# A change to a kernel

A Trainium2 kernel in raw Bass. Each change is traced through the code before it is run; then its result is given, and at the end why.

## The inputs

From the reference program:

~~~python
kernel_name = 'mk_vit_tower_d2_tok_img256_r4_281842'
~~~

The reference program's inputs, by name, type and shape:

~~~text
x: float32 [16, 64, 128, 64]
L0_tok_W: float32 [64, 1152]
L0_attn_qkv_w: float32 [192, 64]
L0_attn_qkv_b: float32 [192]
L0_attn_proj_w: float32 [64, 64]
L0_attn_proj_b: float32 [64]
L0_attn_bias_table: float32 [104]
L0_ffn_route_id: int32 [64]
L0_ffn_Wi: float32 [128, 64]
L0_ffn_bi: float32 [128]
L0_ffn_Wr: float32 [2, 16, 128, 128]
L0_ffn_br: float32 [2, 16, 128]
L0_ffn_Ws: float32 [2, 1, 128, 128]
L0_ffn_bs: float32 [2, 1, 128]
L0_ffn_Wo: float32 [64, 128]
L0_ffn_bo: float32 [64]
L1_attn_qkv_w: float32 [192, 64]
L1_attn_proj_w: float32 [64, 64]
L1_attn_proj_b: float32 [64]
L1_ffn_Wg: float32 [64, 8]
L1_ffn_bg: float32 [8]
L1_ffn_W1: float32 [8, 64, 128]
L1_ffn_b1: float32 [8, 128]
L1_ffn_W2: float32 [8, 128, 64]
L1_ffn_b2: float32 [8, 64]
~~~

## The kernel

This version passes the check below. Parts that the changes do not touch are left out, as marked.

~~~python
from contextlib import ExitStack
import concourse.bass as bass
from concourse import mybir
F32 = mybir.dt.float32
BF16 = mybir.dt.bfloat16
I32 = mybir.dt.int32
ALU = mybir.AluOpType
ACT = mybir.ActivationFunctionType
AX = mybir.AxisListType
B, C, T, V_LEN = 16, 64, 128, 64
N_TOK = 1024
P = 128
JT = N_TOK // P
H, HD = 8, 8
HID = 128
E = 8
G = 4
EPS = 1e-5
PARTS = 3
PROD = PARTS * PARTS * HD
WINDOW = 7
K_MAX = 96
K_NAT = 96
K_ALL = K_MAX + PARTS
UNITS = 16
PV_TILES = ((), (-4, -3, -2, -1), (), (), (), (0, 1, 2, 3), (), ())
HEAD_GROUPS = [(0, 1, 2), (3, 4, 5), (6, 7)]
UNIT = [(h, half) for hs in HEAD_GROUPS for half in (0, 1) for h in hs]
ACC_OF, ACC_FIRST, ACC_LAST = {}, set(), {}
_u = 0
for _n, (_hs, _half) in enumerate((hs, half) for hs in HEAD_GROUPS for half in (0, 1)):
    ACC_FIRST.add(_u)
    for _ in _hs:
        ACC_OF[_u] = _n
        _u += 1
    ACC_LAST[_u - 1] = _n
N_ACC = 6
ROWS_H = HD + 1
TILES = 8
RING_USES = TILES + 1
DMA_QK = (PARTS + 1) * PARTS * 16
SIDE_BANKS = {
    "TOKA": (1, 0), "TOKB": (0,), "TOKC": (0,), "TR": (0, 1), "QK": (0, 1), "QV": (0,), "COMB": (0, 1),
    "PROJ": (0,), "H1": (0, 1), "L0": (0, 1), "L1": (0, 1), "WO": (0,), "GATE": (0,), "MT": (0, 1),
    **{f"FW{e}": (0, 1) for e in range(8)}, **{f"FE{e}": (0,) for e in range(9)},
}
class Lin:
    def __init__(self, k, c):
        self.k, self.c = k, c
    def __add__(self, n):
        return Lin(self.k + n.k, self.c + n.c) if isinstance(n, Lin) else Lin(self.k, self.c + n)
    __radd__ = __add__
    def __sub__(self, n):
        return self + (-n)
    def __mul__(self, n):
        return Lin(self.k * n, self.c * n)
    __rmul__ = __mul__
def side_parts(stages):
    for name, b, *more in stages:
        n = 6 if name == "CR" else max(len(SIDE_BANKS.get(name, ())), 1)
        for k in range(n):
            yield (name, b, k, k == n - 1, *more)
def side_schedule(r, f1, f2, f3, first=False):
    at = {(s, t): [] for s in range(2 * UNITS) for t in range(TILES)}
    def put(s, t, name, b, *more, every=2):
        for k, part in enumerate(side_parts([(name, b, *more)])):
            n = TILES * s + t + every * k
            at[n // TILES, n % TILES].append(part)
    def middle_of(b, n):
        for dn, name, *more in ((0, "COMB"), (4, "CR"), (18, "PROJ", 0), (21, "LN1", "a"),
                                (26, "LN2", "a"), (27, "BO"), (35, "TR", "a"), (40, "H1"), (45, "L0"),
                                (51, "L1"), (57, "WO"), (60, "LN1", "1"), (66, "LN2", "1"),
                                (75, "TR", "1"), (81, "QK", 1), (87, "QV", 1)):
            put(0, n + dn, name, b, *more, every=3 if name == "COMB" else 2)
    if first:
        middle_of(r, 4)
        put(9, 0, "HO0", r + 1)
        put(12, 4, "SCR", r, 1)
        put(12, 3, "VC", r, 1, 0)
        put(13, 2, "RL", r, 1, 0)
    else:
        put(0, 2, "SCR", r, 1)
        put(0, 3, "VC", r, 1, 0)
        put(2, 0, "RL", r, 1, 0)
    if f2:
        put(0, 4, "LX", r + 2, 0)
    if f1:
        put(1, 0, "COMB", r - 1, every=3)
        put(1, 4, "CR", r - 1)
        put(3, 3, "PROJ", r - 1, 1)
        put(3, 4, "LN1", r - 1, "m")
        put(4, 1, "LN2", r - 1, "m")
        put(5, 1, "TR", r - 1, "m")
        put(5, 6, "GATE", r - 1)
        put(6, 0, "GT", r - 1)
        put(6, 5, "RANK", r - 1)
        put(7, 3, "MT", r - 1)
        for e in range(E):
            put(8 + e, 3, f"FW{e}", r - 1, every=1)
            put(8 + e, 7, f"FE{e}", r - 1)
        put(8 + E, 3, f"FE{E}", r - 1)
        put(9 + E, 1, "OUT", r - 1)
    if f2:
        put(3, 3, "TOKA", r + 2)
        put(4, 0, "LX", r + 2, 1)
        put(5, 5 if first else 4, "TOKB", r + 2)
        put(10 if first else 6, 4, "TOKC", r + 2)
        put(16, 2, "LN1", r + 2, "0")
        put(17, 2, "LN2", r + 2, "0")
        put(19, 4, "TR", r + 2, "0")
        put(20, 1, "QK", r + 2, 0)
        put(20, 6, "QV", r + 2, 0)
        put(21, 6, "VC", r + 2, 0, UNITS)
        put(21, 7, "SCR", r + 2, 0)
        put(23, 0, "RL", r + 2, 0, UNITS)
        put(29, 0, "HO0", r + 2)
    if f3:
        put(12, 0, "WCL", r + 1)
        put(15, 0, "WCA", r + 1)
        middle_of(r + 1, 17 * TILES + 3)
    put(18, 6, "HO1", r)
    for parts in at.values():
        banks = [SIDE_BANKS[x[0]][x[2]] for x in parts if x[0] in SIDE_BANKS]
        assert len(banks) == len(set(banks)), parts
    return at
def program_phases():
    start = [("TOKA", 0), ("LX", 0, 1), ("TOKB", 0), ("TOKC", 0), ("LN1", 0, "0"),
             ("LN2", 0, "0"), ("TR", 0, "0"), ("QK", 0, 0), ("QV", 0, 0), ("SCR", 0, 0),
             ("VC", 0, 0, 0), ("RL", 0, 0, 0), ("HO0", 0)]
    first = {(s, t): [] for s in range(UNITS) for t in range(TILES)}
    for s, *stages in ((0, ("LX", 1, 0)), (3, ("TOKA", 1), ("LX", 1, 1)), (5, ("TOKB", 1)),
                       (6, ("TOKC", 1)), (7, ("LN1", 1, "0")), (8, ("LN2", 1, "0")),
                       (9, ("TR", 1, "0")), (10, ("QK", 1, 0), ("WCL", 0)), (11, ("QV", 1, 0)),
                       (13, ("SCR", 1, 0), ("WCA", 0))):
        for k, part in enumerate(side_parts(stages)):
            first[s, 2 * k].append(part)
    middle = [("VC", 1, 0, UNITS), ("RL", 1, 0, UNITS)]
    last = side_schedule(B - 1, True, False, False)
    tail = [x for s in range(UNITS, 2 * UNITS) for t in range(TILES) for x in last.pop((s, t))
            if x[0] != "HO1"]
    v_last = UNITS + 2 * UNITS * (B - 1)
    late = [("SCR", B - 1, 1), ("VC", B - 1, 1, v_last), ("RL", B - 1, 1, v_last)]
    for s in last:
        last[s] = [x for x in last[s] if x[0] not in ("SCR", "VC", "RL")]
    end = tail + list(side_parts([("HO1", B - 1)]))
    f1 = side_schedule(B, True, False, False)
    end += [x for s in sorted(f1) for x in f1[s] if x[0] not in ("SCR", "VC", "RL", "HO1")]
    r = Lin(1, 0)
    return [
        ("serial", None, 0, 0, list(side_parts(start))),
        ("units", (0, 0), 0, 0, first),
        ("serial", None, UNITS, 1, list(side_parts(middle))),
        ("pair", 0, UNITS, 1, side_schedule(0, False, True, True, True)),
        ("pair", 1, 3 * UNITS, 1, side_schedule(1, True, True, True)),
        ("loop", r, Lin(2 * UNITS, UNITS), 1, side_schedule(r, True, True, True)),
        ("pair", B - 2, UNITS + 2 * UNITS * (B - 2), 1, side_schedule(B - 2, True, False, True)),
        ("serial", None, v_last, 2, list(side_parts(late))),
        ("units", (1, B - 1), v_last, 2, last),
        ("serial", None, v_last + UNITS, 2, end),
    ]
LOOP_FROM, LOOP_TO = 2, B - 2
def side_counts(side, before):
    found, now = {}, dict(before)
    steps = side if isinstance(side, dict) else {(0, 0): side}
    for s in sorted(steps):
        for n, (name, _, k, is_last, *_) in enumerate(steps[s]):
            found[s, n] = dict(now)
            if is_last:
                now[name] = now.get(name, 0) + 1
            if name in SIDE_BANKS:
                bank = f"bank{SIDE_BANKS[name][k]}"
                now[bank] = now.get(bank, 0) + 1
    return found, now
NAMES = ["LX", "TOKA", "TOKB", "TOKC", "LN1", "LN2", "TR", "QK", "QV", "SCR", "VC", "RL", "HO0", "HO1",
         "COMB", "CR", "PROJ", "BO", "H1", "L0", "L1", "WO", "GATE", "GT", "RANK", "MT", "OUT", "WCL", "WCA",
         "bank0", "bank1"] + [f"{n}{e}" for e in range(9) for n in ("FE", "FW")]
def counted_phases():
    now, out = dict.fromkeys(NAMES, 0), []
    for phase in program_phases():
        side = phase[4]
        if phase[0] == "loop":
            _, after = side_counts(side, dict.fromkeys(NAMES, 0))
            before = {k: Lin(after[k], now[k] - LOOP_FROM * after[k]) for k in NAMES}
            found, _ = side_counts(side, before)
            now = {k: now[k] + (LOOP_TO - LOOP_FROM) * after[k] for k in NAMES}
        else:
            found, now = side_counts(side, now)
        out.append((*phase, found))
    return out
def unit_of(kind, it, s):
    if kind == "units":
        return it[0], it[1], s
    if s < UNITS:
        return 0, it + 1, s
    if s < 2 * UNITS:
        return 1, it, s - UNITS
    return 0, it + 2, s - 2 * UNITS
def tower_kernel(nc, x, w_dft, dft, const, onehot, qk_w, v_w, pw, qk_scale, wi, routed, shared, wo, bo,
                 table, route, wg, w1, b2, w2, out):
    with ExitStack() as ctx:
        def sb(name, shape, dt=F32):
            return ctx.enter_context(nc.sbuf_tensor(name, shape, dt))
        def bank(name):
            return ctx.enter_context(nc.psum_tensor(name, [P, 512], F32))
        def sem(name):
            return ctx.enter_context(nc.semaphore(name))
        QA = [sb(f"q_rows{a}", [K_ALL, H, N_TOK], BF16) for a in (0, 1)]
        KA = [sb(f"k_rows{a}", [K_ALL, H, N_TOK], BF16) for a in (0, 1)]
        VZ = [sb(f"v_padded{a}", [P, JT, H, 32]) for a in (0, 1)]
        prob = sb("prob", [P, TILES, 512])
        mx = sb("tile_max", [P, 2, 4, 2])
        neg_max = sb("neg_max", [P, 2, 4])
        mres = sb("max_residue", [P, 2, 4])
        mpart = sb("max_parts", [P, 2, PARTS, 4], BF16)
        mrow = sb("max_rows", [4 * PARTS, 2, P], BF16)
        acc_sb = sb("acc_sb", [P, 3, N_TOK])
        xt = sb("x_rows", [P, 8, 256])
        xe = sb("x_edge", [P, V_LEN])
        AB = sb("patch_halves", [P, N_TOK])
        h0n, h0c, h1n, h1c = (sb(n, [P, JT, 64]) for n in ("h0n", "h0c", "h1n", "h1c"))
        xc, sq = sb("centred", [P, JT, 64]), sb("squares", [P, JT, 64])
        ln_s = sb("ln_s", [P, 5, JT])
        XT = sb("ln_rows", [P, N_TOK])
        QF = sb("qk_f32", [P, N_TOK])
        PT = sb("qk_parts", [P, PARTS, N_TOK], BF16)
        Vn = sb("v_natural", [P, JT, 64])
        rec = sb("reciprocals", [P, 512])
        OT = sb("attn_rows", [P, N_TOK])
        WC = sb("group_weights", [P, G, 2, HID + 1])
        WS = sb("shared_weights", [P, 2, HID + 1])
        HE = sb("hidden", [P, 2, N_TOK])
# ... lines 232 to 238 left out
        CT = sb("const", [P, n_const])
# ... lines 240 to 246 left out
        WQK = [sb(f"w_qk{a}", [P, P]) for a in (0, 1)]
        WV = [sb(f"w_v{a}", [P, 64]) for a in (0, 1)]
        WP = [sb(f"w_proj{a}", [P, 64]) for a in (0, 1)]
        scl = sb("qk_scale", [P, 1])
        WI = sb("w_in", [P, HID])
        WO = sb("w_out", [P, 64])
        bob = sb("b_out", [P, 64])
        WG = sb("w_gate", [P, E])
# ... lines 255 to 260 left out
        scr = [nc.dram_tensor(f"q_scratch{a}", (PARTS, 64, N_TOK), BF16, kind="Internal").ap()
               for a in (0, 1)]
        scr_k = [nc.dram_tensor(f"k_scratch{a}", (H, PARTS, HD, N_TOK), BF16, kind="Internal").ap()
                 for a in (0, 1)]
        NAT = [bank("nat0"), bank("nat1"), bank("nat2")]
        ST = [bank("st0"), bank("st1")]
        ACC = bank("acc")
        SIDE = [bank("side0"), bank("side1")]
# ... lines 269 to 290 left out
        PHASES = counted_phases()
        block = ctx.enter_context(nc.Block())
        def counter(reg):
            def at(n):
                if isinstance(n, Lin):
                    if n.k:
                        assert n.k * LOOP_FROM + n.c > 0 and n.k > 0, (n.k, n.c)
                        return reg[0] * n.k + n.c
                    n = n.c
                return max(n, 0)
            return at
        def run_phases(eng, reg, body):
            for kind, it, v0, grp, side, found in PHASES:
                if kind == "loop":
                    with eng.Fori(LOOP_FROM, LOOP_TO) as r:
                        reg[0] = r
                        body("pair", it, v0, grp, side, found)
                else:
                    body(kind, it, v0, grp, side, found)
        def boundaries(kind, grp, v0, it):
            steps = UNITS if kind == "units" else 2 * UNITS
            starts = kind == "units" or it == 0 and not isinstance(it, Lin)
            ends = kind == "units" or (not isinstance(it, Lin) and it == B - 2)
            return steps, starts, ends
        def vc_index(a, b):
            if a == 1:
                return 2 * b + 3 if isinstance(b, Lin) or b < B - 1 else 2 * b + 2
            return 2 * b if isinstance(b, Lin) or b > 0 else 1
        N_SET_DMA = [0]
        SET_DVE, SET_POOL = 12, 10
        @block.sync
        def _(eng):
            reg = [None]
            at = counter(reg)
            def alone(_):
                eng.sem_inc(sp_passed, 1)
            n_dma = [0]
            def load(dst, src, done=s_dma):
                eng.dma_start(dst, src).then_inc(done, 16)
                n_dma[0] += 16 if done is s_dma else 0
            def load_x(b, half):
                item = x[b if isinstance(b, int) else reg[0] * b.k + b.c]
                for hh in range(2):
                    eng.dma_start(xt[64 * hh:64 * hh + 64, :, :],
                                  item.rearrange("c (m h j) v -> c m h (j v)", h=2, j=4)
                                  [:, 8 * half:8 * half + 8, hh]).then_inc(x_in, 16)
                if half == 0:
                    for hh in range(2):
                        eng.dma_start(xe[64 * hh:64 * hh + 64, :], item[:, T - 1, :]).then_inc(edge_in, 16)
# ... lines 340 to 372 left out
            def max_dma(kind, it, v0, s):
                a, b, u = unit_of(kind, it, s)
                h, half = UNIT[u]
                eng.dma_start(QA[a][K_MAX:K_ALL, h, half * 512:half * 512 + 512],
                              mrow[:, s % 2, :]).then_inc(maxrow_in[s % 2], 16)
            def side_stage(stage, n, v0):
                name, b, _, _, *more = stage
                if name == "LX":
                    half = more[0]
                    alone(eng.wait_ge(x_used, at(2 * b + half)))
                    load_x(b, half)
                elif name == "SCR":
                    a = more[0]
                    alone(eng.wait_ge(split_p, at(3 * (n["SCR"] + 1))))
                    alone(eng.wait_ge(qk_in[a], at(DMA_QK * b)))
                    eng.dma_start(scr[a].rearrange("i p n -> p i n"), PT[0:64, :, :]).then_inc(scr_out, 16)
                    for j in range(PARTS):
                        eng.dma_start(scr_k[a][:, j], PT[64:P, j, :]).then_inc(scr_out, 16)
                elif name == "RL":
                    a, at_unit = more
                    alone(eng.wait_ge(scr_out, at(16 * (1 + PARTS) * (n["RL"] + 1))))
                    alone(eng.wait_ge(st_ready, at(TILES * (v0 + at_unit))))
                    for i in range(PARTS):
                        rows = slice(PARTS * HD * i, PARTS * HD * (i + 1))
                        for j in range(PARTS):
                            row = PARTS * HD * i + HD * j
                            eng.dma_start(QA[a][row:row + HD, :, :],
                                          scr[a][i, 0:64, :].rearrange("(h d) n -> d h n", d=HD))\
                                .then_inc(qk_in[a], 16)
                        eng.dma_start(KA[a][rows, :, :],
                                      scr_k[a].rearrange("h j d n -> (j d) h n")).then_inc(qk_in[a], 16)
                elif name == "WCL":
                    alone(eng.wait_ge(hid_ready, at(6 * b)))
                    for g in range(G):
                        idx = b * G + g if isinstance(b, int) else reg[0] * (b.k * G) + (b.c * G + g)
                        e = eng.value_load(routes[0:1, bass.ds(idx, 1)], min_val=0, max_val=15)
                        eng.dma_start(WC[:, g, :, :], routed[bass.ds(e, 1)].squeeze(0)).then_inc(wc_in, 16)
                elif name == "OUT":
                    item = b if isinstance(b, int) else reg[0] * b.k + b.c
                    alone(eng.wait_ge(y_add, at(8 * (b + 1))))
                    eng.dma_start(out[item].rearrange("(p j) d -> p j d", j=JT), yacc[:, :, :])\
                        .then_inc(out_dma, 16)
            def body(kind, it, v0, grp, side, found):
                if kind == "serial":
                    for n, stage in enumerate(side):
                        side_stage(stage, found[(0, 0), n], v0 if stage[0] not in ("RL", "VC") else 0)
                    return
                steps, starts, ends = boundaries(kind, grp, v0, it)
                if starts:
                    alone(eng.wait_ge(mrow_ready, at(v0 + 2 + 2 * grp + 1)))
                    max_dma(kind, it, v0, 0)
                for s in range(steps):
                    if not (ends and s + 1 >= steps):
                        alone(eng.wait_ge(mrow_ready, at(v0 + (s + 1) + 2 + 2 * grp + 1)))
                        max_dma(kind, it, v0, s + 1)
                    for t in range(TILES):
                        for n, stage in enumerate(side[s, t]):
                            side_stage(stage, found[(s, t), n], v0)
            run_phases(eng, reg, body)
            alone(eng.wait_ge(out_dma, at(16 * B)))
        @block.tensor
        def _(eng):
            reg = [None]
            at = counter(reg)
            eng.wait_ge(s_dft, 48)
            for part, w in enumerate((acc_sb, HE)):
                wv = w[0:18, 0:2, :].rearrange("f a (o c) -> f a o c", c=64)
                for o in range(32):
# ... lines 441 to 451 left out
            def side_bank(n, k, use=0, passed=None):
                eng.wait_ge(side_free[k], at(n[f"bank{k}"] + use))
                if passed is not None:
                    eng.sem_inc(passed, 1)
                return SIDE[k]
            def tok_block(n, dst, cols, rhs):
                for j in range(4):
                    mm = eng.matmul(dst[:, 0:cols], Wf[:, j, :, :].rearrange("p a o -> p (a o)"), rhs(j),
                                    start=(j == 0), stop=(j == 3))
                return mm
            def side_stage(stage, n):
                name, b, k, is_last, *more = stage
                if name in ("TOKA", "TOKB"):
                    half = name == "TOKB"
# ... lines 466 to 475 left out
                    mm.then_inc(side_full[0], 1)
                elif name == "TOKC":
                    eng.wait_ge(ab_ready, at(3 * (b + 1)))
                    bk = side_bank(n, 0)
# ... lines 480 to 559 left out
                elif name.startswith("FE"):
                    e = int(name[2:])
                    if e == 0:
                        eng.wait_ge(mt_ready, at(2 * (b + 1)))
                    else:
                        eng.wait_ge(he_ready, at(16 * b + 2 * e))
                    bk = side_bank(n, 0)
                    for j in range(JT):
                        c = slice(j * P, j * P + P)
                        w, m = (B2[:, :], MTf[:, c]) if e == 0 else (W2[:, e - 1, :], HE[:, (e - 1) % 2, c])
                        mm = eng.matmul(bk[:, j * 64:j * 64 + 64], m, w, start=(j == 0), stop=True,
                                        skip_group_check=True)
# ... lines 572 to 577 left out
            def parts_turn(idx, s, v):
                eng.wait_ge(nat_free, at(idx - len(NAT) + 1))
                eng.matmul(NAT[s[0]][0:4 * PARTS, 0:P], mpart[:, s[1], :, :].rearrange("p i q -> p (i q)"),
                           ident_b[:, :], start=True, stop=True).then_inc(nat_ready, 1)
            def turn_in(v0, grp, s, real, last=False):
                idx = RING_USES * v0 + (RING_USES * s + 2 * grp if not last else RING_USES * (s - 1) + 2 * grp + 1)
                place = (RING_USES * s + 2 * grp if not last else RING_USES * (s - 1) + 2 * grp + 1) % len(NAT)
                if real:
                    eng.wait_ge(parts_ready, at(v0 + s - 1))
                parts_turn(idx, (place, s % 2), None)
            def nat(kind, it, v0, grp, s, k):
                a, b, u = unit_of(kind, it, s)
                h, half = UNIT[u]
                if u == 0 and k == 0:
                    eng.wait_ge(qk_in[a], at(DMA_QK * (b + 1)))
                use = RING_USES * s + 2 * grp + 1 + k
                eng.wait_ge(nat_free, at(RING_USES * v0 + use - len(NAT) + 1))
                c, kh = half * 512 + (k // 2) * P, k % 2
                eng.matmul(NAT[use % len(NAT)][:, :], QA[a][0:K_NAT, h, c:c + P],
                           KA[a][0:K_NAT, h, kh * 512:kh * 512 + 512], start=True, stop=True)\
                    .then_inc(nat_ready, 1)
            def scores(kind, it, v0, s, t):
                a, b, u = unit_of(kind, it, s)
                h, half = UNIT[u]
                if t == 0:
                    if isinstance(v0, Lin):
                        units = Lin(v0.k // 2, v0.c // 2) + s // 2 + 1
                    else:
                        units = v0 // 2 + s // 2 + 1
                    eng.wait_ge(maxrow_in[s % 2], at(16 * units))
                eng.wait_ge(exp_done, at(TILES * (v0 + s) + t - 1))
                eng.matmul(ST[t % 2][:, :], KA[a][0:K_ALL, h, t * P:t * P + P],
                           QA[a][0:K_ALL, h, half * 512:half * 512 + 512], start=True, stop=True)\
                    .then_inc(st_ready, 1)
            def pv(a, b, u, v, si, t):
                h, half = UNIT[u]
                acc = ACC_OF[u]
                if u == 0 and t == 0:
                    eng.wait_ge(vc_done, at(vc_index(a, b)))
                eng.wait_ge(exp_done, at(TILES * v + t + 1))
                if u in ACC_FIRST and t == 0:
                    eng.wait_ge(acc_free, at(N_ACC * si + acc))
# ... lines 620 to 623 left out
                mm.then_inc(pv_done, 1)
            def body(kind, it, v0, grp, side, found):
                if kind == "serial":
                    for n, stage in enumerate(side):
                        side_stage(stage, found[(0, 0), n])
                    return
                steps, starts, ends = boundaries(kind, grp, v0, it)
                si0 = Lin(v0.k // UNITS, v0.c // UNITS) if isinstance(v0, Lin) else v0 // UNITS
                if starts:
                    for s in range(3):
                        turn_in(v0, grp, s, s == 2)
                        for k in range(TILES):
                            nat(kind, it, v0, grp, s, k)
                def pv_at(s, t):
                    if s < 0:
                        if not starts:
                            pv(1, it - 1, UNITS - 1, v0 - 1, si0 - 1, t)
                        return
                    a, b, u = unit_of(kind, it, s)
                    pv(a, b, u, v0 + s, si0 + s // UNITS, t)
                for s in range(steps):
                    ahead = s + 3
                    has_nat = not (ends and ahead >= steps)
                    if not (ends and s + 1 >= steps):
                        turn_in(v0, grp, ahead, True, last=(ends and s + 2 == steps))
                    for t in range(TILES):
                        for n, stage in enumerate(side[s, t]):
                            side_stage(stage, found[(s, t), n])
                        if has_nat:
                            nat(kind, it, v0, grp, ahead, t)
                        scores(kind, it, v0, s, t)
                        for tile in PV_TILES[t]:
                            pv_at(s + tile // TILES, tile % TILES)
                if ends:
                    for t in range(PV_TILES[1][0] + TILES, TILES):
                        pv_at(steps - 1, t)
            run_phases(eng, reg, body)
        @block.scalar
        def _(eng):
# ... lines 663 to 667 left out
            def full(n, k, use=0):
                eng.wait_ge(side_full[k], at(n[f"bank{k}"] + use + 1))
                return SIDE[k]
            by_patch = AB[:, :].rearrange("p (j v n) -> p j v n", j=JT, n=2)
            def half_patches(bk, half):
                v = bk[:, :].rearrange("p (m v) -> p m v", m=8)
                eng.activation(by_patch[0:64, :, :, half], v[0:64], ACT.Copy)
                if half == 1:
                    eng.activation(by_patch[64:P, JT - 1, :, 0], v[64:P, 0, :], ACT.Copy)
                return eng.activation(by_patch[64:P, 0:JT - 1, :, half], v[64:P, 1:8, :], ACT.Copy)
            def side_stage(stage, n):
                name, b, k, is_last, *more = stage
                if name == "TOKA" and k == 0:
                    eng.wait_ge(h0n_ready, at(b))
# ... lines 682 to 723 left out
                elif name in ("L0", "L1"):
# ... lines 725 to 728 left out
                    for g in (2 * k, 2 * k + 1):
                        c = (g % 2) * 256
                        dst = HE[:, 1, g * 256:g * 256 + 256].rearrange("p (j q) -> p j q", j=JT) \
                            if ll == 0 else \
                            HE[:, 0, :].rearrange("p (j g q) -> p j g q", j=JT, g=G)[:, :, g, :]
                        ins = eng.activation(dst, bk[:, c:c + 256].rearrange("p (j q) -> p j q", j=JT),
# ... lines 735 to 759 left out
            def acc_out(u, si):
                acc = ACC_LAST[u]
                if acc == 0:
                    eng.wait_ge(tail_d, at(2 * si))
                g, half = acc // 2, acc % 2
                eng.wait_ge(pv_done, at(TILES * (UNITS * si + u + 1)))
                eng.activation(acc_sb[:, g, half * 512:half * 512 + 512], ACC[:, :], ACT.Copy)\
                    .then_inc(acc_free, 1)
            def body(kind, it, v0, grp, side, found):
                if kind == "serial":
                    for n, stage in enumerate(side):
                        side_stage(stage, found[(0, 0), n])
                    return
                steps, starts, ends = boundaries(kind, grp, v0, it)
                si0 = Lin(v0.k // UNITS, v0.c // UNITS) if isinstance(v0, Lin) else v0 // UNITS
                for s in range(steps):
                    for t in range(TILES):
                        m = TILES * (v0 + s) + t
                        eng.wait_ge(st_ready, at(m + 1))
                        eng.wait_ge(pv_done, at(m - TILES + 1))
                        eng.activation(prob[:, t, :], ST[t % 2][:, :], ACT.Exp).then_inc(exp_done, 1)
                        if t == 2:
                            if s > 0 and (s - 1) % UNITS in ACC_LAST:
                                acc_out((s - 1) % UNITS, si0 + (s - 1) // UNITS)
                            elif s == 0 and not starts:
                                acc_out(UNITS - 1, si0 - 1)
                        for n, stage in enumerate(side[s, t]):
                            side_stage(stage, found[(s, t), n])
                if ends:
                    acc_out(UNITS - 1, si0 + (steps - 1) // UNITS)
            run_phases(eng, reg, body)
        @block.vector
        def _(eng):
# ... lines 793 to 795 left out
            def step(ins):
                ins.then_inc(s_dve, 1)
                done[0] += 1
                eng.wait_ge(s_dve, done[0])
# ... lines 800 to 833 left out
            def full(n, k, use=0):
                eng.wait_ge(side_full[k], at(n[f"bank{k}"] + use + 1))
                return SIDE[k]
            def nat3(bk):
                return bk[:, :].rearrange("p (j c) -> p j c", j=JT)
            def side_stage(stage, n):
                name, b, k, is_last, *more = stage
                if name == "TOKC":
                    eng.wait_ge(ho0, at(b))
                    bk = full(n, 0)
# ... lines 844 to 846 left out
                elif name == "LN1":
# ... lines 848 to 852 left out
                    elif more[0] == "1":
                        eng.wait_ge(h1n_ready, at(b + 1))
                    else:
                        eng.wait_ge(hres, at(n["PROJ"]))
                    eng.tensor_reduce(ln_s[:, 0, :], src[:, :, :], AX.X, ALU.add).then_inc(ln_d, 1)
# ... lines 858 to 866 left out
                    eng.sem_inc(xt_used, 1)
                elif name == "CR" and k < 4:
                    c, before = k * P, 2 * n["CR"]
                    if k == 0:
                        eng.wait_ge(side_full[1], at(n["bank1"]))
                        eng.wait_ge(hres, at(n["CR"]))
                        eng.wait_ge(tail_d, at(before))
                    ins = eng.reciprocal(rec[:, c:c + P], SIDE[1][:, c:c + P])
                    if k == 3:
                        ins.then_inc(side_free[1], 1)
                        eng.wait_ge(side_free[1], at(n["bank1"]))
                        eng.sem_inc(tail_d, 1)
                elif name == "CR":
                    hf = k - 4
                    rows = slice(64 * hf, 64 * hf + 64)
                    if hf == 0:
                        eng.wait_ge(tail_d, at(2 * n["CR"] + 1))
                        eng.wait_ge(side_full[0], at(n["bank0"]))
                    ins = eng.tensor_tensor(OT[0:64, hf * 512:hf * 512 + 512], SIDE[0][rows, :],
                                            rec[rows, :], ALU.mult)
                    if is_last:
                        ins.then_inc(side_free[0], 1)
                        eng.wait_ge(side_free[0], at(n["bank0"]))
                        eng.sem_inc(tail_d, 1)
                elif name == "PROJ":
                    h, turn = (h0c, ho0) if more[0] == 0 else (h1c, ho1)
                    eng.wait_ge(turn, at(b + 1))
                    bk = full(n, 0)
                    eng.tensor_tensor(h[:, :, :], nat3(bk), h[:, :, :], ALU.add).then_inc(side_free[0], 1)
                    eng.wait_ge(side_free[0], at(n["bank0"] + 1))
                    eng.sem_inc(hres, 1)
                elif name == "WO":
                    eng.wait_ge(bo_done, at(b + 1))
                    eng.wait_ge(ho1, at(b))
                    bk = full(n, 0)
                    eng.tensor_tensor(h1n[:, :, :], nat3(bk), h0c[:, :, :], ALU.add).then_inc(side_free[0], 1)
                    eng.wait_ge(side_free[0], at(n["bank0"] + 1))
                    eng.sem_inc(h1n_ready, 1)
                elif name == "GATE":
                    eng.wait_ge(xt_ready, at(2 * n["TR"]))
                    bk = full(n, 0)
                    eng.tensor_copy(gs[:, :, :].rearrange("p j e -> p (j e)"), bk[:, 0:JT * E])\
                        .then_inc(side_free[0], 1)
                    eng.wait_ge(side_free[0], at(n["bank0"] + 1))
                    eng.sem_inc(gate_d, 1)
                    other = gs[:, :, :].unsqueeze(2).to_broadcast([P, JT, E, E])
                    own = gs[:, :, :].unsqueeze(3).to_broadcast([P, JT, E, E])
                    eng.tensor_tensor(xc[:, :, :].rearrange("p j (e f) -> p j e f", e=E),
                                      other, own, ALU.is_ge).then_inc(gate_d, 1)
                elif name == "GT":
                    other = gs[:, :, :].unsqueeze(2).to_broadcast([P, JT, E, E])
                    own = gs[:, :, :].unsqueeze(3).to_broadcast([P, JT, E, E])
                    eng.tensor_tensor(sq[:, :, :].rearrange("p j (e f) -> p j e f", e=E),
                                      other, own, ALU.is_gt).then_inc(gate_d, 1)
                elif name == "RANK":
                    eng.wait_ge(gate_p, at(3 * (b + 1)))
                    eng.tensor_reduce(rank[:, :, :], xc[:, :, :].rearrange("p j (e f) -> p j e f", e=E),
                                      AX.X, ALU.add).then_inc(gate_d, 1)
                    eng.wait_ge(gate_d, at(5 * b + 4))
                    eng.wait_ge(fe_t, at(8 * b))
                    eng.tensor_scalar(mask[:, :, :], rank[:, :, :], 1.5, None, ALU.is_lt).then_inc(gate_d, 1)
                elif name.startswith("FE"):
                    e = int(name[2:])
                    bk = full(n, 0)
                    if e == 0:
                        eng.wait_ge(out_dma, at(16 * b))
                        eng.tensor_tensor(yacc[:, :, :], nat3(bk), h1c[:, :, :], ALU.add)\
                            .then_inc(side_free[0], 1)
                        eng.wait_ge(side_free[0], at(n["bank0"] + 1))
                        eng.sem_inc(y_init, 1)
                        return
                    eng.wait_ge(y_add, at(8 * b + max(e - 2, 0)))
                    eng.tensor_tensor(ytmp[:, (e - 1) % 2], nat3(bk),
                                      mask[:, :, e - 1:e].to_broadcast([P, JT, 64]), ALU.mult)\
                        .then_inc(side_free[0], 1)
                    eng.wait_ge(side_free[0], at(n["bank0"] + 1))
                    eng.sem_inc(fe_t, 1)
            def rows_out(v0, grp, s, dma_seen, last=False):
                idx = RING_USES * v0 + (RING_USES * s + 2 * grp if not last else RING_USES * (s - 1) + 2 * grp + 1)
                place = (RING_USES * s + 2 * grp if not last else RING_USES * (s - 1) + 2 * grp + 1) % len(NAT)
                half = Lin(v0.k // 2, v0.c // 2) if isinstance(v0, Lin) else v0 // 2
                eng.wait_ge(maxrow_in[s % 2], at(16 * (half + dma_seen)))
                eng.wait_ge(nat_ready, at(idx + 1))
                eng.tensor_copy(mrow[:, s % 2, :], NAT[place][0:4 * PARTS, 0:P]).then_inc(nat_free, 1)
                eng.wait_ge(nat_free, at(idx + 1))
                eng.sem_inc(mrow_ready, 1)
            def reduce_tile(v0, grp, s, k):
                use = RING_USES * s + 2 * grp + 1 + k
                eng.wait_ge(nat_ready, at(RING_USES * v0 + use + 1))
                if k == 0:
                    eng.wait_ge(negm_ready, at(v0 + s - 1))
                eng.tensor_reduce(mx[:, s % 2, k // 2, k % 2:k % 2 + 1], NAT[use % len(NAT)][:, :], AX.X, ALU.max)\
                    .then_inc(nat_free, 1)
            def unit_max(v0, grp, s):
                eng.wait_ge(nat_free, at(RING_USES * v0 + RING_USES * s + 2 * grp + 1 + TILES))
                eng.wait_ge(parts_ready, at(v0 + s - 1))
                eng.tensor_reduce(neg_max[:, s % 2, :], mx[:, s % 2, :, :], AX.X, ALU.max, negate=True)\
                    .then_inc(negm_ready, 1)
            def body(kind, it, v0, grp, side, found):
                if kind == "serial":
                    for n, stage in enumerate(side):
                        side_stage(stage, found[(0, 0), n])
                    return
                steps, starts, ends = boundaries(kind, grp, v0, it)
                if starts:
                    for s in range(3):
                        rows_out(v0, grp, s, 0)
                        for k in range(TILES):
                            reduce_tile(v0, grp, s, k)
                        unit_max(v0, grp, s)
                for s in range(steps):
                    ahead = s + 3
                    if not (ends and s + 1 >= steps):
                        rows_out(v0, grp, ahead, ahead // 2 - 1, last=(ends and s + 2 == steps))
                    for k in range(TILES):
                        if not (ends and ahead >= steps):
                            reduce_tile(v0, grp, ahead, k)
                        for n, stage in enumerate(side[s, k]):
                            side_stage(stage, found[(s, k), n])
                    if not (ends and ahead >= steps):
                        unit_max(v0, grp, ahead)
            run_phases(eng, reg, body)
        @block.gpsimd
        def _(eng):
            reg = [None]
            at = counter(reg)
            def alone(_):
                eng.sem_inc(pool_passed, 1)
            n_set = [0]
            def clear(ap, value=0.0):
                eng.memset(ap, value).then_inc(s_pool, 1)
                n_set[0] += 1
                eng.wait_ge(s_pool, n_set[0])
            clear(QA[1][64:K_ALL, :, :])
            clear(KA[1][64:K_MAX, :, :])
            clear(KA[1][K_MAX:K_ALL, :, :], 1.0)
            for a in (0, 1):
                clear(VZ[a][:, :, :, :])
            clear(MTf[:, :])
            clear(OT[64:P, :])
            eng.wait_ge(s_dve, 1)
            clear(XT[64:65, :], 1.0)
            clear(OT[64:65, :], 1.0)
            for a in (0, 1):
                for pos in range(3):
                    heads = [hs[pos] for hs in HEAD_GROUPS if pos < len(hs)]
                    c = ROWS_H * pos + HD
                    ins = eng.memset(VZ[a][:, :, heads[0]:heads[-1] + 1:3, c:c + 1], 1.0)
            ins.then_inc(s_pool, 1)
            eng.wait_ge(s_pool, SET_POOL)
            eng.wait_ge(s_dma, N_SET_DMA[1])
            def wide(col):
                return ln_s[:, col, :].unsqueeze(2).to_broadcast([P, JT, 64])
            def side_stage(stage, n, v0):
                name, b, _, is_last, *more = stage
                if not is_last:
                    return
                if name == "LN1":
                    src = {"0": h0n, "a": h0c, "1": h1n, "m": h1c}[more[0]]
                    k6 = 6 * n["LN1"]
                    alone(eng.wait_ge(ln_d, at(2 * n["LN1"] + 1)))
                    alone(eng.wait_ge(xt_ready, at(2 * n["LN1"])))
                    alone(eng.wait_ge(gate_d, at(5 * n["RANK"])))
                    eng.tensor_scalar(ln_s[:, 1, :], ln_s[:, 0, :], 1.0 / 64, 0.0, ALU.mult, ALU.add)\
                        .then_inc(ln_p, 1)
                    alone(eng.wait_ge(ln_p, at(k6 + 1)))
                    eng.tensor_tensor(xc[:, :, :], src[:, :, :], wide(1), ALU.subtract).then_inc(ln_p, 1)
                    alone(eng.wait_ge(ln_p, at(k6 + 2)))
                    eng.tensor_tensor(sq[:, :, :], xc[:, :, :], xc[:, :, :], ALU.mult).then_inc(ln_p, 1)
                elif name == "LN2":
                    k6 = 6 * n["LN2"]
                    alone(eng.wait_ge(ln_d, at(2 * n["LN2"] + 2)))
                    eng.tensor_scalar(ln_s[:, 3, :], ln_s[:, 2, :], 1.0 / 64, EPS, ALU.mult, ALU.add)\
                        .then_inc(ln_p, 1)
                    alone(eng.wait_ge(ln_p, at(k6 + 4)))
                    eng.tensor_tensor(ln_s[:, 4, :], ln_s[:, 3, :], half_pow, ALU.pow).then_inc(ln_p, 1)
                    alone(eng.wait_ge(ln_p, at(k6 + 5)))
                    eng.tensor_tensor(xc[:, :, :], xc[:, :, :], wide(4), ALU.mult).then_inc(ln_p, 1)
                elif name == "QK":
                    q = n["QK"]
                    alone(eng.wait_ge(qk_act, at(4 * (q + 1))))
                    eng.tensor_tensor(QF[:, :], QF[:, :], PT[:, 0, :], ALU.subtract).then_inc(split_p, 1)
                    alone(eng.wait_ge(split_p, at(3 * q + 1)))
                    eng.tensor_scalar(PT[:, 1, :], QF[:, :], 1.0, 0.0, ALU.mult, ALU.add).then_inc(split_p, 1)
                    alone(eng.wait_ge(split_p, at(3 * q + 2)))
                    eng.tensor_tensor(PT[:, 2, :], QF[:, :], PT[:, 1, :], ALU.subtract).then_inc(split_p, 1)
                elif name == "VC":
                    a, at_unit = more
                    alone(eng.wait_ge(vn_ready, at(n["VC"] + 1)))
                    alone(eng.wait_ge(pv_done, at(TILES * (v0 + at_unit))))
                    vh = Vn[:, :, :].rearrange("p j (h d) -> p j h d", d=HD)
                    for pos in range(3):
                        heads = [hs[pos] for hs in HEAD_GROUPS if pos < len(hs)]
                        sl = slice(heads[0], heads[-1] + 1, 3)
                        c = ROWS_H * pos
                        ins = eng.tensor_copy(VZ[a][:, :, sl, c:c + HD], vh[:, :, sl, :])
                    ins.then_inc(vc_done, 1)
                elif name == "HO0":
                    alone(eng.wait_ge(h1n_ready, at(b)))
                    alone(eng.wait_ge(h0n_ready, at(b + 1)))
                    eng.tensor_copy(h0c[:, :, :], h0n[:, :, :]).then_inc(ho0, 1)
                elif name == "HO1":
                    alone(eng.wait_ge(y_init, at(b)))
                    alone(eng.wait_ge(h1n_ready, at(b + 1)))
                    eng.tensor_copy(h1c[:, :, :], h1n[:, :, :]).then_inc(ho1, 1)
                elif name == "BO":
                    eng.tensor_tensor(h0c[:, :, :], h0c[:, :, :],
                                      bob[:, :].unsqueeze(1).to_broadcast([P, JT, 64]), ALU.add)\
                        .then_inc(bo_done, 1)
                elif name == "WCA":
                    alone(eng.wait_ge(wc_in, at(16 * G * (b + 1))))
                    for g in range(G):
                        ins = eng.tensor_tensor(WC[:, g, :, :], WC[:, g, :, :], WS[:, :, :], ALU.add)
                    ins.then_inc(wc_ready, 1)
                elif name == "GATE":
                    for m, (tile, tri) in enumerate(((xc, low), (sq, upp))):
                        alone(eng.wait_ge(gate_d, at(5 * b + 2 + m)))
                        eng.tensor_tensor(tile[:, :, :], tile[:, :, :],
                                          tri.unsqueeze(1).to_broadcast([P, JT, 64]), ALU.mult)\
                            .then_inc(gate_p, 1)
                    alone(eng.wait_ge(gate_p, at(3 * b + 2)))
                    eng.tensor_tensor(xc[:, :, :], xc[:, :, :], sq[:, :, :], ALU.add).then_inc(gate_p, 1)
                elif name.startswith("FE") and name != "FE0":
                    e = int(name[2:]) - 1
                    alone(eng.wait_ge(fe_t, at(8 * b + e + 1)))
                    alone(eng.wait_ge(y_add, at(8 * b + e)))
                    alone(eng.wait_ge(y_init, at(b + 1)))
                    eng.tensor_tensor(yacc[:, :, :], yacc[:, :, :], ytmp[:, e % 2], ALU.add).then_inc(y_add, 1)
            def split_max(v0, grp, s):
                v = v0 + s
                alone(eng.wait_ge(negm_ready, at(v + 1)))
                alone(eng.wait_ge(nat_ready, at(RING_USES * v0 + RING_USES * s + 2 * grp + 1)))
                p, nm, rs = mpart[:, s % 2], neg_max[:, s % 2, :], mres[:, s % 2, :]
                eng.tensor_scalar(p[:, 0, :], nm, 1.0, 0.0, ALU.mult, ALU.add).then_inc(mchain, 1)
                alone(eng.wait_ge(mchain, at(3 * v + 1)))
                eng.tensor_tensor(rs, nm, p[:, 0, :], ALU.subtract).then_inc(mchain, 1)
                alone(eng.wait_ge(mchain, at(3 * v + 2)))
                eng.tensor_scalar(p[:, 1, :], rs, 1.0, 0.0, ALU.mult, ALU.add).then_inc(mchain, 1)
                alone(eng.wait_ge(mchain, at(3 * v + 3)))
                eng.tensor_tensor(p[:, 2, :], rs, p[:, 1, :], ALU.subtract).then_inc(parts_ready, 1)
            def body(kind, it, v0, grp, side, found):
                if kind == "serial":
                    for n, stage in enumerate(side):
                        side_stage(stage, found[(0, 0), n], 0)
                    return
                steps, starts, ends = boundaries(kind, grp, v0, it)
                if starts:
                    for s in range(3):
                        split_max(v0, grp, s)
                for s in range(steps):
                    for t in range(TILES):
                        for n, stage in enumerate(side[s, t]):
                            side_stage(stage, found[(s, t), n], v0)
                    if not (ends and s + 3 >= steps):
                        split_max(v0, grp, s + 3)
            run_phases(eng, reg, body)
def kernel(**inputs):
# ... lines 1124 to 1129 left out
    def rows(*parts, n=P):
        m = np.concatenate([np.asarray(p, f).reshape(-1, p.shape[-1]) for p in parts])
        return np.concatenate([m, np.zeros((n - m.shape[0], m.shape[1]), f)])
# ... lines 1133 to 1140 left out
    comb = np.zeros((3, P, P), f)
    for g, heads in enumerate(HEAD_GROUPS):
        for pos, h in enumerate(heads):
            for c in range(4):
                for d in range(HD):
# ... lines 1146 to 1150 left out
    arrays["const"] = np.concatenate(
        [eye, *comb, np.tile(low, (P, 1)), np.tile(upp, (P, 1)), eye[:, 0:64] + eye[:, 64:128],
# ... lines 1153 to 1176 left out
    aps = {k: nc.dram_tensor(f"in_{k}", v.shape, _mybir.dt.from_np(v.dtype), kind="ExternalInput").ap()
           for k, v in arrays.items()}
    result = nc.dram_tensor("out_h", (B, N_TOK, 64), F32, kind="ExternalOutput").ap()
# ... lines 1180 to 1183 left out
~~~

## The check

Each version is built for the chip and then run in the instruction-level simulator with its race detector on. The run must end, and the outputs must be finite and agree with the reference within bounds. A version can fail by a data race, a semaphore race, a deadlock, NaN or inf, wrong values, a read of memory that it has not written, or a refusal by the build. The simulator fills memory that was never written with NaN and refuses most reads of bytes that still belong to an earlier tile.

## Change 1, to the kernel above

~~~diff
--- before.py
+++ after.py
@@ -979,12 +979,17 @@
                     if not (ends and s + 1 >= steps):
                         rows_out(v0, grp, ahead, ahead // 2 - 1, last=(ends and s + 2 == steps))
                     for k in range(TILES):
+                        when = divmod(TILES * s + k - 2, TILES)
+                        if s > 0 or k >= 2:
+                            for n, stage in enumerate(side[when]):
+                                side_stage(stage, found[when, n])
                         if not (ends and ahead >= steps):
                             reduce_tile(v0, grp, ahead, k)
-                        for n, stage in enumerate(side[s, k]):
-                            side_stage(stage, found[(s, k), n])
                     if not (ends and ahead >= steps):
                         unit_max(v0, grp, ahead)
+                for when in ((steps - 1, TILES - 2), (steps - 1, TILES - 1)):
+                    for n, stage in enumerate(side[when]):
+                        side_stage(stage, found[when, n])
             run_phases(eng, reg, body)
         @block.gpsimd
         def _(eng):
~~~

### Trace

1. The diff has two edits, both in the vector block's `body`.
 - Inside `for k in range(TILES)`: the side stages of slot `[s, k]`, formerly after `reduce_tile(ahead, k)`, are replaced by those of slot 8s+k-2, placed before `reduce_tile(ahead, k)`. Touched: `side_free`, `side_full`, `nat_ready`, `nat_free`, and both SIDE banks.
 - After the step loop: a flush of slots (steps-1, 6) and (steps-1, 7).

2. Are stages lost, repeated or given the wrong counts? At s=0, k=0 and 1 are skipped; k=2 gives `divmod(0, 8)` = (0,0). At s=1, k=0 gives `divmod(6, 8)` = (0,6). In a pair the last in-loop value is 253 = (31,5), and the flush takes (31,6) and (31,7). Each slot runs once, in the same order. `found[when, n]` has the key form ((s,t), n) that `side_counts` builds. Indexing is sound.

3. No operand changes, so engine and memory legality stay as they were. Every consumer still raises its semaphore only after its own access.

4. What must the vector queue pass before a side stage of slot m? Formerly `reduce_tile` m; now `reduce_tile` m+1. That one waits `nat_ready` at `RING_USES * v0 + use + 1`. TensorE issues the matching matmul in `nat(kind, it, v0, grp, ahead, t)`, which stands after TensorE's side stages of slot m+1. Question: does any TensorE side stage in slot m+1 need what the vector stage of slot m frees? `side_bank` waits `side_free[k]` at `n["bank{k}"]`, so every earlier use of that bank must have been freed. A vector-consumed bank reused exactly one slot later would close a cycle; two slots later is fine.

5. The loop schedule (first=False), bank 0 stages drained by VectorE. PROJ 27, next TOKA part 1 at 29: gap 2, and slot 27's work comes before reduce 29 while TensorE has already issued nat 28, so it is clear. GATE 46, next TOKC 52. TOKC 52, next MT 59. FE0 71, next FW1 75. FE7 127, next FE8 131, next COMB 139. CR frees bank 0 at 153, next TR 156. PROJ 157, next QK 161. WO 196, next TR 214. The steady loop has no gap of 1 there.

6. The `units` phase before it puts parts at even tiles `2 * k`, so gaps are at least 2. TOKC is alone at (6,0), followed by TR at (9,0). Clear.

7. Pair 0 calls `side_schedule(0, False, True, True, True)`, so first is True and `middle_of(r, 4)` applies. Bank 0 slots: COMB 4, PROJ 22, TOKA 29, TR 39, H1 44, TOKB 45, L0 49, L1 55, WO 61, TR 79. Then `put(10 if first else 6, 4, "TOKC", r + 2)` gives slot 84, and `(81, "QK", 1)` gives 4+81 = 85, whose part 0 is on bank 0. The gap is 1. The schedule's assert compares only banks within one slot, so the build-time assertion does not object.

8. Counts at that place. The serial start uses bank 0 six times (TOKA, TOKB, TOKC, TR, QK, QV), the units phase six more, and pair 0 ten before slot 84. TOKC has n["bank0"]=22 and QK has 23. So QK's bank wait is `side_free[0]` ≥ 23, which needs the drain of TOKC. That drain is on VectorE: `if name == "TOKC"` takes `bk = full(n, 0)`.

9. The queues at s=10, ahead=13, v0=16, grp=1. VectorE: slot 84 = (10,4) runs at k=6, after `reduce_tile(v0, grp, 13, 5)`. There use = 117+2+1+5 = 125, and the wait is `nat_ready` ≥ 144+125+1 = 270. TensorE: it finishes t=4, then at t=5 takes QK first and waits for `side_free[0]` ≥ 23; `nat(..., 13, 5)`, the 270th increment, comes behind it. VectorE waits for 270, TensorE waits for 23, and neither moves. Before the change, VectorE ran TOKC after `reduce_tile` k=4, whose matmul preceded QK.

10. Left-out lines: TensorE's QK body and the last lines of VectorE's TOKC are not printed. The printed `side_bank` helper and the `bank` counting cover both. H1 at 44 with TOKB at 45 is also a gap of 1, but H1 has no printed vector branch, so nothing is rested on it.

11. Remaining places. GpSimd's GATE at slot 46 waits for GT at 48, now run at k=2 of step 6. VectorE and TensorE there need `parts_ready` only through the earlier unit, so that closes. The flushed slots need no later matmul.

12. Weighing: the cycle at pair 0, step 10, tiles 4 and 5, rests on queue order and fixed counts, so it occurs on every schedule. Nothing earlier shows a race or bad value. The forecast is that the run stops with TensorE and VectorE waiting on each other.

Verdict before the run: it deadlocks (chance of passing: 4 in 100).

### Result

The version deadlocked.

~~~text
DeadlockException: Deadlock detected!
simulate(): machine quiescent with 34 timeline(s) still parked — deadlock:
  core 0 I-13896: parked on SemWait { wait: SyncWait { sync_type: semaphore, id: 114, ant_name: Some("st_ready"), wait_mode: sem_ge_imm, wait_value: Some(214), wait_reg: None }, receive_overhead_ns: 4 }
  core 0 I-19553: parked on SemWait { wait: SyncWait { sync_type: semaphore, id: 106, ant_name: Some("nat_ready"), wait_mode: sem_ge_imm, wait_value: Some(270), wait_reg: None }, receive_overhead_ns: 7 }
  core 0 I-24837: parked on SemWait { wait: SyncWait { sync_type: semaphore, id: 134, ant_name: Some("qk_act"), wait_mode: sem_ge_imm, wait_value: Some(12), wait_reg: None }, receive_overhead_ns: 8 }
  core 0 I-308: parked on SemWait { wait: SyncWait { sync_type: semaphore, id: 111, ant_name: Some("mrow_ready"), wait_mode: sem_ge_imm, wait_value: Some(33), wait_reg: None }, receive_overhead_ns: 0 }
  core 0 I-3156: parked on SemWait { wait: SyncWait { sync_type: semaphore, id: 120, ant_name: Some("side_free0"), wait_mode: sem_ge_imm, wait_value: Some(23), wait_reg: None }, receive_overhead_ns: 29 }
[cut]
~~~

## Trying a fix

Step 9 of the trace found this cycle: `nat_ready` 270 is VectorE's wait, `side_free0` 23 TensorE's. The delayed drain needs two tiles between TOKC and the next bank 0 use. Slot 83 supplies them before QK at 85 and keeps the delay.

~~~diff
--- before.py
+++ after.py
@@ -105,5 +105,5 @@
         put(4, 0, "LX", r + 2, 1)
         put(5, 5 if first else 4, "TOKB", r + 2)
-        put(10 if first else 6, 4, "TOKC", r + 2)
+        put(10 if first else 6, 3 if first else 4, "TOKC", r + 2)
         put(16, 2, "LN1", r + 2, "0")
         put(17, 2, "LN2", r + 2, "0")
~~~

TOKC's drain now follows `reduce_tile` 84, whose matmul precedes QK's bank wait at 85. TR's bank 0 use at 79 stays before TOKC, so order and counts hold. The run already passed H1 at 44 and TOKB at 45. The remaining gap of 1, TR at 156 and PROJ at 157, rests on TR likely being drained by ScalarE. Left-out branches, or an ordering that only the delay exposes, are the risk. Chance of passing: 85 in 100.

The patched version passed the check.

The patched version passed, so the move of TOKC from slot 84 to 83 was the only mend this check needed. It cures the fault: the two-tile delay stands everywhere and no wait was added. It gives up one tile of TOKC's later placement in pair 0. That TR is drained by ScalarE was a guess at left-out lines; the pass fits it, since a drain of TR by VectorE would close the same kind of cycle at slots 156 and 157, but TensorE's PROJ lines are not printed either. The patched version was not run on a chip.

## Why change 1 failed

The rule comes from the code: each engine waits inside its own ordered stream, so a drain must not stand behind a matmul that TensorE issues only after that drain. Before the change, TOKC's drain followed `reduce_tile` k=4, whose matmul precedes QK.

A chip would hang too (not run): the Trainium skill's TensorE page keeps VectorE strictly FIFO and matmuls in program order.

The trace in hindsight. The forecast was right, by the real cause. Steps 7 to 9 decided it: slots 84 and 85, ten earlier bank 0 uses in the pair, 22 before TOKC and 23 before QK, use = 125, waits of 270 and 23. All recount correctly and the two waits stand in the message. Step 10 left the TensorE QK body and the end of the TOKC drain unseen; the parked `side_free0` wait at 23 fits what it assumed. It also set aside H1 at 44 with TOKB at 45; the run reached step 10, so that pair did not block. Step 5 lists only bank 0, but CR frees bank 1 at slots 18 and 149, with the next uses at 27 and 158, so no cycle is missed there. The patched version, which widened only the distance from TOKC to QK, passed.

To carry over. When one engine's side work is shifted by some tiles against its main loop, list for each bank that engine drains the distance to the next use, including the special first-pair schedule, and compare it with the shift. An assertion that only compares banks within one slot does not cover this.
